# A change to a kernel

A Trainium2 kernel in raw Bass. Each change is traced through the code before it is run; then its result is given, and at the end why.

## The inputs

The reference program's inputs, by name, type and shape:

~~~text
L0_attn_x: float32 [1, 2048, 128]
L0_attn_w_down_q: float32 [64, 128]
L0_attn_w_down_kv: float32 [64, 128]
L0_attn_w_up_q: float32 [1024, 64]
L0_attn_w_up_k: float32 [1024, 64]
L0_attn_w_up_v: float32 [1024, 64]
L0_attn_w_out: float32 [128, 1024]
L0_attn_ln_scale: float32 [128]
L0_attn_ln_bias: float32 [128]
L0_ffn_Wg: float32 [16, 128]
L0_ffn_W1: float32 [16, 128, 128]
L0_ffn_b1: float32 [16, 128]
L0_ffn_W2: float32 [16, 128, 128]
L0_ffn_b2: float32 [16, 128]
L0_ffn_W3: float32 [16, 128, 128]
L0_ffn_b3: float32 [16, 128]
L1_attn_W_dkv: float32 [128, 32]
L1_attn_W_uk: float32 [32, 512]
L1_attn_W_uv: float32 [32, 512]
L1_attn_W_dq: float32 [128, 64]
L1_attn_W_uq: float32 [64, 512]
L1_attn_W_qr: float32 [64, 256]
L1_attn_W_kr: float32 [128, 32]
L1_attn_W_out: float32 [512, 128]
L1_attn_idx_wq: float32 [128, 256]
L1_attn_idx_wk: float32 [128, 64]
L1_attn_idx_w: float32 [4]
L1_attn_raw_delta: float32 [16]
L1_ffn_t_emb: float32 [4, 128]
L1_ffn_sw1: float32 [128, 256]
L1_ffn_sb1: float32 [256]
L1_ffn_sw3: float32 [128, 256]
L1_ffn_sb3: float32 [256]
L1_ffn_sw2: float32 [256, 128]
L1_ffn_sb2: float32 [128]
L1_ffn_w1: float32 [8, 128, 128]
L1_ffn_b1: float32 [8, 128]
L1_ffn_w2: float32 [8, 128, 128]
L1_ffn_b2: float32 [8, 128]
~~~

## The kernel

This version passes the check below. Parts that the changes do not touch are left out, as marked.

~~~python
import math
from contextlib import ExitStack
import numpy as np
import concourse.bass as bass
from concourse import mybir
F32 = mybir.dt.float32
F16 = mybir.dt.float16
BF16 = mybir.dt.bfloat16
U16 = mybir.dt.uint16
U32 = mybir.dt.uint32
ALU = mybir.AluOpType
ACT = mybir.ActivationFunctionType
AX = mybir.AxisListType
P = 128
T = 2048
NT = T // P
D = 128
CH = 512
NCH = T // CH
LN_EPS = 1e-5
H0 = 16
DH0 = 64
# ... lines 23 to 27 left out
ROUTE_SCALE = 2.5
H1 = 8
DH1 = 64
CKV = 32
CQ = 64
ROPE1 = 32
HALF1 = ROPE1 // 2
NIDX = 4
KTS = 96
LW = 64
FAR = KTS - LW
SCALE1 = float((DH1 + ROPE1) ** -0.5)
E1 = 8
HS = 256
HR = 128
class Order:
    def __init__(self, eng, sem):
        self.eng, self.sem, self.n = eng, sem, 0
    def mark(self, ins):
        ins.then_inc(self.sem, 1)
        self.n += 1
    def wait(self):
        self.eng.wait_ge(self.sem, self.n)
    def link(self, ins):
        self.mark(ins)
        self.wait()
def inverse_root(dve, own, work, var_ready, std_ready, k):
    stats, mv, var, std, rec, t, rstd = work
    dve.wait_ge(std_ready, k + 1)
    own.link(dve.reciprocal(rec[:], std[:]))
    own.link(dve.tensor_tensor(t[:], rec[:], rec[:], ALU.mult))
    own.link(dve.tensor_tensor(t[:], t[:], var[:], ALU.mult))
    own.link(dve.tensor_scalar(t[:], t[:], -0.5, 1.5, ALU.mult, ALU.add))
    own.link(dve.tensor_tensor(rstd[:], rec[:], t[:], ALU.mult))
def layer_norm(dve, own, src, dst, work, var_ready, std_ready, k, normed=None):
# ... lines 63 to 72 left out
        ins = dve.tensor_scalar(dst[:, i, :], src[:, i, :], mv[:, i, 0:1], rstd[:, i:i + 1], ALU.subtract, ALU.mult)
# ... lines 74 to 79 left out
def norm_work(sb, tag):
    return (sb(f"stats{tag}", [P, NT, 6], F32), sb(f"mv{tag}", [P, NT, 2], F32),
            *(sb(f"{n}{tag}", [P, NT], F32) for n in ("var", "std", "rec", "newton", "rstd")))
def allocators(nc, ctx):
    return (lambda n, s, d: ctx.enter_context(nc.sbuf_tensor(n, s, d)),
            lambda n, s, d: ctx.enter_context(nc.psum_tensor(n, s, d)),
            lambda n: ctx.enter_context(nc.semaphore(n)))
def latents(nc, dram, x, ident, keep):
    with ExitStack() as ctx:
        sb, ps, sem = allocators(nc, ctx)
# ... lines 90 to 97 left out
        work = norm_work(sb, "0")
# ... lines 99 to 122 left out
            def _(act):
                def high_half(i):
                    w = keep[weights[i]]
                    act.wait_ge(w_in[i % 2], 16 * (i // 2 + 1))
                    act.activation(w[:], stage[i % 2][:, 0:w.shape[1]], ACT.Copy).then_inc(w_high, 1)
                high_half(0)
                high_half(1)
                for k in range(2):
                    act.wait_ge(var0, k + 1)
                    act.activation(work[3][:], work[2][:], ACT.Sqrt).then_inc(std0, 1)
                for i in range(2, len(weights)):
                    high_half(i)
# ... lines 135 to 164 left out
            def _(pool):
                for i, w in enumerate(weights):
                    cols = slice(0, keep[w].shape[1])
                    pool.wait_ge(w_high, i + 1)
                    pool.tensor_tensor(keep[w][LAT0:P, :], stage[i % 2][LAT0:P, cols], keep[w][LAT0:P, :],
                                       ALU.subtract).then_inc(w_split, 1)
                pool.wait_ge(xh_ready, 1)
                pool.wait_ge(w_split, len(weights))
                pool.tensor_tensor(x[:], x[:], xa[:], ALU.add)
# ... lines 174 to 191 left out
KPAIR = KT0 // 2
STEPS = NCH * KPAIR
ALL = H0 * STEPS
QT = CH // P
VW = 2 * DH0 + 1
LAG = 4
SLOTS = 5
WIDE = 3
SCORES = 3
AUX = 3
ROPED = 4
QRING = 4
def rope_at(kind, h, c):
    g = NCH * h + c
    if kind == "k":
        return max(STEPS * (h - 1) - 5 + KPAIR * c, 1) if h else -24 + c
    return max(KPAIR * g - 17, -9 if g == 1 else 0) if g else -25
def aux_units():
    plan = []
    for h in range(H0):
        for c in range(NCH):
            g, end = NCH * h + c, KPAIR * (NCH * h + c + 1) + LAG
            for kind in "kq":
                plan += [(rope_at(kind, h, c), "rope", (kind, h, c, part)) for part in range(2)]
            plan += [(KPAIR * g - 12.5 + n / 2, "max", (g, n)) for n in range(NCH * QT)]
            plan += [(KPAIR * g - 3.5, "shift", g), (end, "norm", g)]
            plan += [(end + 1.5, "turn", g), (end + 3, "out", g)] if h % 2 else []
        plan += [(STEPS * h - 15 + 2 * i, "v", (h, i)) for i in range(2)]
    return sorted(plan, key=lambda w: w[0])
def in_step(plan, st):
    if st < 0:
        return [w[1:] for w in plan if w[0] < 0]
    if st == ALL:
        return [w[1:] for w in plan if w[0] >= ALL]
    return [w[1:] for w in plan if st <= w[0] < st + 1]
def heads(nc, dram, x, keep):
    with ExitStack() as ctx:
        sb, ps, sem = allocators(nc, ctx)
# ... lines 230 to 258 left out
        def chunk(kind, h, c):
            return (ka[h % 2], kb[h % 2], slice(c * CH, (c + 1) * CH)) if kind == "k" else (
                qa[(NCH * h + c) % QRING], qb[(NCH * h + c) % QRING], slice(0, CH))
        with nc.Block() as block:
            @block.gpsimd
            def _(pool):
                def rope_low(r):
                    kind, h, c = ropes[r]
                    a, b, cols = chunk(kind, h, c)
                    dst = a if kind == "k" else b
                    pool.wait_ge(hi_ready, r + 1)
                    pool.tensor_tensor(dst[0:LAT0, cols], roped[r % ROPED][0:LAT0, :], a[0:LAT0, cols], ALU.subtract
                                       ).then_inc(lo_ready, 1)
                def low_half(n):
                    slot, wide = n % SLOTS, n % WIDE
                    pool.wait_ge(probs_ready, 2 * n + 2)
                    pool.tensor_tensor(probs_lo[:, slot], probs[:, wide], probs_hi[:, slot], ALU.subtract
                                       ).then_inc(low_ready, 1)
# ... lines 277 to 285 left out
                def high_halves(r):
                    kind, h, c = ropes[r]
                    a, b, cols = chunk(kind, h, c)
                    act.wait_ge(aux_free, unit_no["rope", (kind, h, c, 1)] + 1)
                    if kind == "k":
                        act.activation(b[0:LAT0, cols], roped[r % ROPED][0:LAT0, :], ACT.Copy)
                    act.activation(a[:, cols], roped[r % ROPED][:], ACT.Copy).then_inc(hi_ready, 1)
                def exponentials(n):
                    slot, wide = n % SLOTS, n % WIDE
                    if n >= SLOTS:
                        act.wait_ge(probs_used, n - SLOTS + 1)
                    if n >= WIDE:
                        act.wait_ge(low_ready, n - WIDE + 1)
                    for i in range(2):
                        tile = 2 * n + i
                        bank = scores[tile % SCORES][:]
                        act.wait_ge(scores_ready, tile + 1)
                        act.activation(probs_hi[:, slot, i], bank, ACT.Exp, scale=float(DH0) ** -0.5)
                        act.activation(probs[:, wide, i], bank, ACT.Exp, scale=float(DH0) ** -0.5).then_inc(probs_ready, 1)
# ... lines 305 to 312 left out
            def _(dve):
# ... lines 314 to 355 left out
                def negated_maxima(g):
                    dve.wait_ge(aux_free, unit_no["max", (g, NCH * QT - 1)] + 1)
                    dve.tensor_reduce(shift[g % 2][:], part_max[g % 2][:], AX.X, ALU.max, negate=True
                                      ).then_inc(shift_ready, 1)
                def normalise(g):
                    sums = acc[g % 2][:, 0:QT * (DH0 + 1)].rearrange("p (t c) -> p t c", c=DH0 + 1)
                    c, m = g % NCH, g // NCH % 2
                    dve.wait_ge(probs_used, KPAIR * (g + 1))
                    dve.reciprocal(inv[g % 2][:].unsqueeze(2), sums[:, :, DH0:DH0 + 1]).then_inc(inv_ready, 1)
                    dve.wait_ge(inv_ready, g + 1)
                    dve.tensor_tensor(heads_out[:, QT * c:QT * c + QT, m, :], sums[:, :, 0:DH0],
                                      inv[g % 2][:].unsqueeze(2).broadcast_to([P, QT, DH0]), ALU.mult
                                      ).then_inc(norm_ready, 1)
# ... lines 369 to 379 left out
            def _(pe):
                def fill(kind, arg):
# ... lines 382 to 425 left out
                    ins.then_inc(aux_full, 1)
                def score(n, i):
                    g, h, tile = n // KPAIR, n // STEPS, 2 * n + i
                    if n % KPAIR == 0 and i == 0:
# ... lines 430 to 478 left out
        sb, _, sem = allocators(nc, ctx)
# ... lines 480 to 495 left out
    def turn():
        for c in range(NCH):
            if c >= 2:
                pe.wait_ge(added, c - 1)
            for j in range(4):
                t = 4 * c + j
                ins = pe.transpose(bank[c % 2][:, j * P:(j + 1) * P], yT[:, t * P:(t + 1) * P], ident[:])
            ins.then_inc(turned, 1)
    def add():
        for c in range(NCH):
            dve.wait_ge(turned, c + 1)
            rows = x[:, 4 * c:4 * c + 4, :].rearrange("p t d -> p (t d)")
            dve.tensor_tensor(rows, rows, bank[c % 2][:], ALU.add).then_inc(added, 1)
    return turn if dve is None else add
RING0 = 4
BIAS_AT = 2
DOWN_LAG = 3
def layer0_experts(nc, dram, x, ident):
    with ExitStack() as ctx:
        sb, ps, sem = allocators(nc, ctx)
# ... lines 516 to 540 left out
        work = norm_work(sb, "1")
# ... lines 542 to 555 left out
        def every_expert(eng, body):
            for e in range(RING0):
                body(e, e, True)
            with eng.Fori(1, E0 // RING0 - 1) as quad:
                for m in range(RING0):
                    body(quad * RING0 + m, m, True)
            for m in range(RING0):
                body(E0 - RING0 + m, m, m + 2 < RING0)
        SMALL = 3
        with nc.Block() as block:
# ... lines 566 to 569 left out
                def load(e, m):
                    for j, n in enumerate(("e0_w1", "e0_w3", "e0_w2")):
                        sp.dma_start(w[m][:, j, :], dram[n][bass.ds(e, 1), :, :].rearrange("a d i -> (a d) i")
                                     ).then_inc(w_in[m], 16)
                    sp.dma_start(b13[m][:], dram["e0_b13"][bass.ds(e, 1), :, :].rearrange("a i j -> (a i) j")
                                 ).then_inc(w_in[m], 16)
                def expert(e, m, ahead):
                    if not known(e, RING0):
                        sp.wait_ge(down_full, (e - RING0 + 1) * NCH)
                    load(e, m)
# ... lines 580 to 594 left out
                def split(e, m):
                    act.wait_ge(w_in[m], (e - m) * (64 // RING0) + 64)
                    if not known(e, RING0):
                        act.wait_ge(down_full, (e - RING0 + 1) * NCH)
                    act.activation(w_hi[m][:], w[m][:], ACT.Copy).then_inc(w_hi_ready, 1)
                def high(n, c):
                    act.wait_ge(hid_ready, n + 1)
                    if not known(n, NCH):
                        act.wait_ge(down_full, n - NCH + 1)
                    act.activation(hid_hi[c][:], hid[c % 2][:], ACT.Copy).then_inc(hi_ready, 1)
# ... lines 605 to 632 left out
                def split(e, m):
                    pool.wait_ge(w_hi_ready, e + 1)
                    pool.tensor_tensor(w_lo[m][:], w[m][:], w_hi[m][:], ALU.subtract).then_inc(w_lo_ready, 1)
                def expert(e, m, ahead):
                    for c in range(NCH):
                        n = e * NCH + c
                        pool.wait_ge(hi_ready, n + 1)
                        if not known(n, NCH):
                            pool.wait_ge(down_full, n - NCH + 1)
                        pool.tensor_tensor(hid_lo[c][:], hid[c % 2][:], hid_hi[c][:], ALU.subtract
                                           ).then_inc(lo_ready, 1)
                        if c == 1 and ahead:
                            split(e + 2, (m + 2) % RING0)
# ... lines 646 to 653 left out
                def top8(values):
                    for t in range(NT):
                        own.mark(dve.max(top[:, t, :], values[:, t, :]))
                    own.wait()
                    for t in range(NT):
                        own.mark(dve.max_index(at[:, t, :], top[:, t, :], values[:, t, :]))
                    own.wait()
                    own.link(dve.tensor_copy(atf[:], at[:]))
                def mark(mask, n, count):
                    places = iota[:, 0:n].unsqueeze(1).broadcast_to([P, NT, n])
                    for k in range(count):
                        own.link(dve.tensor_tensor(hit[:, :, 0:n] if k else mask, places,
                                                   atf[:, :, k:k + 1].broadcast_to([P, NT, n]), ALU.is_equal))
                        if k:
                            own.link(dve.tensor_tensor(mask, mask, hit[:, :, 0:n], ALU.add))
# ... lines 669 to 687 left out
                def add_biases():
                    for c in range(NCH):
                        dve.wait_ge(bias_full, c + 1)
                        rows = x[:, 4 * c:4 * c + 4, :].rearrange("p t d -> p (t d)")
                        dve.tensor_tensor(rows, rows, bank[c % 2][:], ALU.add).then_inc(bias_added, 1)
                    dve.wait_ge(bias_added, NCH)
                def add_down(n, c, e):
                    dve.wait_ge(down_full, n + 1)
                    if not (isinstance(n, int) and n < NCH):
                        dve.wait_ge(down_added, n - NCH + 1)
                    for j in range(4):
                        t = 4 * c + j
                        ins = dve.scalar_tensor_tensor(x[:, t, :], down[c % 2][:, j, :], s[:, t, bass.ds(e, 1)],
                                                       x[:, t, :], ALU.mult, ALU.add)
                    ins.then_inc(down_added, 1)
# ... lines 703 to 719 left out
            def _(pe):
# ... lines 721 to 749 left out
                def put_down(n, c, m):
                    pe.wait_ge(lo_ready, n + 1)
                    if not known(n, 2):
                        pe.wait_ge(down_added, n - 1)
                    for j in range(4):
                        tokens, out = slice(j * P, (j + 1) * P), down[c % 2][:, j, :]
                        pe.matmul(out, hid_hi[c][:, tokens], w_hi[m][:, 2, :], start=True, stop=False)
                        pe.matmul(out, hid_hi[c][:, tokens], w_lo[m][:, 2, :], start=False, stop=False)
                        ins = pe.matmul(out, hid_lo[c][:, tokens], w_hi[m][:, 2, :], start=False, stop=True)
                    ins.then_inc(down_full, 1)
                def expert(e, m, ahead):
                    pe.wait_ge(w_lo_ready, e + 1)
                    for c in range(NCH):
# ... lines 763 to 768 left out
                        for j, out in ((0, up[c % 2]), (1, gate[c % 2])):
                            pe.matmul(out[:], w_hi[m][:, j, :], xn_hi[:, cols], start=True, stop=False)
                            pe.matmul(out[:], w_hi[m][:, j, :], xn_lo[:, cols], start=False, stop=False)
                            ins = pe.matmul(out[:], w_lo[m][:, j, :], xn_hi[:, cols], start=False, stop=True)
                        ins.then_inc(up_full, 1)
                        if not known(n, DOWN_LAG):
# ... lines 775 to 780 left out
KW = CKV + ROPE1
QW = 2 * ROPE1 + CKV
NQ = H1 * ROPE1
GROUP = 16
NG = P // GROUP
HALF = NG // 2
WIN = 2 * P
SC = WIN + P
SPIN = 2
SOFT = 4
def index_width(t):
    return KTS if t == 0 else t * P + P - LW
def rotate(eng, own, dst, mu, cos, sin, turned, swapped):
    own.mark(eng.tensor_tensor(turned, mu, cos, ALU.mult))
    lo, hi = slice(0, HALF1), slice(HALF1, ROPE1)
    last = lambda ap, cols: ap[(slice(None),) * (ap.ndim - 1) + (cols,)]
    own.mark(eng.tensor_tensor(last(swapped, lo), last(mu, hi), last(sin, lo), ALU.mult))
    own.mark(eng.tensor_tensor(last(swapped, hi), last(mu, lo), last(sin, hi), ALU.mult))
    own.wait()
    return eng.tensor_tensor(dst, turned, swapped, ALU.add)
def projections1(nc, dram, x, ident, keep):
    with ExitStack() as ctx:
        sb, ps, sem = allocators(nc, ctx)
        xnT = sb("a1_xnT", [P, T], F32)
        wkvr = sb("wkvr", [P, KW], F32)
        wdq = sb("a1_wdq", [P, CQ], F32)
        wuq = sb("wuq", [DH1, H1, CQ], F32)
# ... lines 808 to 820 left out
        cqT = spare[0:CQ, :]
        near_key = spare[:, 0:NT * KW].rearrange("p (t k) -> p t k", k=KW)
        work = norm_work(sb, "2")
        bank = [ps(f"a1_bank{i}", [P, CH], F32) for i in range(4)]
# ... lines 825 to 837 left out
        jobs += [("nout", i) for i in range(2)] + [("near", c) for c in range(NCH)]
        by_vector = lambda kind, i: kind in ("ki", "qi") or (kind == "q" and i % 2 == 1)
        free_no = {j: n + 1 for n, j in enumerate(j for j in jobs if not by_vector(*j))}
        hi_no = {j: n + 1 for n, j in enumerate(j for j in jobs if j[0] in ("ki", "qi"))}
        low_no = {j: n + 1 for n, j in enumerate(j for j in jobs if by_vector(*j))}
        PARTS = 1 + NT // SOFT
# ... lines 844 to 848 left out
        with nc.Block() as block:
            @block.sync
            def _(sp):
                for dst, src in loads:
                    sp.dma_start(dst if isinstance(dst, bass.AP) else dst[:], dram[src]).then_inc(w_in, 16)
                sp.wait_ge(keep["rows_ready"], 1)
                sp.dma_start(keep["table"].rearrange("(t p) d -> p t d", p=P), rows[:]).then_inc(keep["table_out"], 16)
                sp.wait_ge(keep["table_out"], 16)
            @block.scalar
            def _(act):
                act.wait_ge(var, 1)
                act.activation(work[3][:], work[2][:], ACT.Sqrt).then_inc(std, 1)
                def drain(n):
                    kind, i = jobs[n]
                    src = bank[n % 4]
                    copies = {
# ... lines 865 to 875 left out
                        "nout": lambda: [(nout[:, 4 * i:4 * i + 4, :],
                                          src[0:CKV, :].rearrange("c (h n) -> c h n", h=4))],
                        "near": lambda: [(near[:, P + i * CH:P + (i + 1) * CH], src[0:KW, :])],
                    }
                    kv = src[:].rearrange("p (t k) -> p t k", k=KW)
                    act.wait_ge(full, n + 1)
                    for out, in_ in copies[kind]():
                        ins = act.activation(out, in_, ACT.Copy, scale=SCALE1 if kind == "wqq" else 1.0)
                    ins.then_inc(hi_ready if kind in ("ki", "qi") else free, 1)
                for n, job in enumerate(jobs):
                    if job[0] in ("ki", "qi") or job in free_no:
                        drain(n)
                    for k in begin.get(job, []):
                        act.wait_ge(free, free_no[("q", SOFT * k - 2) if k else ("kv", 1)])
                        if k:
# ... lines 891 to 893 left out
                        act.activation(soft(e, k), soft(e, k), ACT.Exp, scale=-1.0).then_inc(e_ready, 1)
                    for k in finish.get(job, []):
                        act.wait_ge(u_ready, k + 1)
                        act.activation(soft(u, k), soft(u, k), ACT.Ln).then_inc(ln_ready, 1)
            @block.vector
            def _(dve):
# ... lines 900 to 902 left out
                def new_keys():
                    dve.wait_ge(mu_ready, 1)
                    dve.tensor_copy(rows[:, :, CKV:], mu_k[:]).then_inc(keep["rows_ready"], 1)
                    dve.wait_ge(w_in, len(loads) * 16)
                    own.mark(dve.tensor_copy(near_key[:, :, ROPE1:], rows[:, :, 0:CKV]))
                    rotate(dve, own, near_key[:, :, 0:ROPE1], mu_k[:], cos_k[:], sin_k[:], soft(e, 0), soft(u, 0)
                           ).then_inc(near_ready, 1)
                for n, (kind, i) in enumerate(jobs):
# ... lines 911 to 916 left out
                    elif kind == "qi":
                        low = qi[DH1:, i // NCH, (i % NCH) * CH:(i % NCH + 1) * CH]
                        dve.wait_ge(hi_ready, hi_no[kind, i])
                        dve.tensor_tensor(low, src[DH1:, :], low, ALU.subtract).then_inc(low_free, 1)
                    elif kind == "q" and i % 2:
                        dve.wait_ge(full, n + 1)
                        dve.tensor_copy(QN[:, i, :, ROPE1:ROPE1 + CKV],
                                        src[:, 0:H1 * CKV].rearrange("p (h c) -> p h c", h=H1))
                        dve.tensor_copy(QN[:, i, :, 0:ROPE1], src[:, H1 * CKV:].rearrange("p (h r) -> p h r", h=H1)
                                        ).then_inc(low_free, 1)
                    for k in begin.get((kind, i), []):
                        dve.wait_ge(e_ready, k + 1)
                        own.link(dve.tensor_scalar(soft(u, k), soft(e, k), 1.0, None, ALU.add))
                        dve.scalar_tensor_tensor(soft(e, k), soft(u, k), -1.0, soft(e, k), ALU.add, ALU.subtract
                                                 ).then_inc(u_ready, 1)
                    for k in finish.get((kind, i), []):
                        dve.wait_ge(ln_ready, k + 1)
                        own.link(dve.tensor_tensor(soft(u, k), soft(u, k), soft(e, k), ALU.subtract))
                        dve.scalar_tensor_tensor(pre(k), pre(k), 0.0, soft(u, k), ALU.max, ALU.add
                                                 ).then_inc(mu_ready, 1)
                        if k == 0:
                            new_keys()
            @block.tensor
            def _(pe):
                def fill(n):
# ... lines 942 to 953 left out
                    elif kind == "kv":
                        for j in range(8):
                            t = 8 * i + j
                            ins = mm(b[:, j * KW:(j + 1) * KW], xnT[:, t * P:(t + 1) * P], wkvr[:])
                    elif kind == "cq":
                        ins = mm(b[0:CQ, :], wdq[:], xnT[:, cols])
# ... lines 960 to 972 left out
                    else:
                        for j in range(4):
                            ins = pe.transpose(b[0:KW, j * P:(j + 1) * P], near_key[:, 4 * i + j, :], ident[:])
                    ins.then_inc(full, 1)
                for n, (kind, i) in enumerate(jobs):
                    if n < NCH:
                        pe.wait_ge(normed, n + 1)
                    if n == NCH:
                        pe.wait_ge(w_in, len(loads) * 16)
                        pe.wait_ge(free, NCH)
                    if (kind, i) == ("q", 0):
                        pe.wait_ge(free, free_no["wqq", 0])
                    if (kind, i) == ("near", 0):
                        pe.wait_ge(near_ready, 2)
                    fill(n)
RING = 3
PLACES = 6
A_SLOT = 24
EARLY = 3
EARLY_SLOTS = A_SLOT - 2
RANK_SLOTS = NT * NG + NG
RANK_OPS = 1 + 3 * (FAR // 8)
RANK_FIXED = 64
Q_SLOTS = (0, 3, 4, 7)
def index_schedule():
    slots = {}
    steps = []
    for n in range(NT + 1):
        idx = [("idx", n, i) for i in range(len(index_chunks(n)) * NIDX)] if n < NT else []
        rank = [("rank", n - 1, i) for i in range(RANK_OPS)] if n else []
        work = [w for i in range(len(idx) + len(rank)) for w in (idx[i:i + 1] + rank[i:i + 1])]
        if n < EARLY:
            for i, w in enumerate(work):
                slots.setdefault((n * len(work) + i) * EARLY_SLOTS // (EARLY * len(work)), []).append(w)
        else:
            steps += work
    cost = lambda w: (index_width(w[1]) if w[0] == "rank" else 0 if w[2] % NIDX == 0 else
                      min(CH, index_width(w[1]) - w[2] // NIDX * CH)) + RANK_FIXED
    total, done, shares = sum(map(cost, steps)), 0, RANK_SLOTS - EARLY_SLOTS
    slot, scored = 0, {}
    for w in steps:
        slot = max(slot, done * shares // total)
        if w[0] == "idx":
            scored[w[1]] = slot
        else:
            slot = max(slot, scored.get(w[1], -1) + 1)
        slots.setdefault(EARLY_SLOTS + slot, []).append(w)
        done += cost(w)
    return slots
def selected_schedule(slot, ranking):
    j = slot - A_SLOT
    group = lambda kind, j: [(kind, j // NG, j % NG)] if 0 <= j < NT * NG else []
    before = [w[1:] for w in ranking.get(slot - 1, []) if w[0] == "idx"]
    t, c, y = j // NG, (j + 1) // NG - 1, (j + 1) // NG - 2
    sums = {2: [("p", c, 0)], 3: [("p", c, 2), ("p", c, 4)], 4: [("ctx", c, 0)], 6: [("p", c, 1), ("p", c, 3)],
            7: [("p", c, 5), ("ctx", c, 1)]}
    work = [("relu", *w) for w in before]
    work += group("score", j - 1)
    work += [("q", 0, i) for i in range(4)] if j == 0 else []
    work += [("y", y, 0)] if (j + 1) % NG == 0 and 0 <= y < NT else []
    work += group("far", j) + group("max", j - 2) + group("exp", j - 3)
    work += [("q", t + 1, Q_SLOTS.index(j % NG))] if j % NG in Q_SLOTS and 0 <= t < NT - 1 else []
    work += group("den", j - 4) + group("norm", j - 5)
    work += sums.get((j + 1) % NG, []) if 0 <= c < NT else []
    work += [("sum", *w) for w in before]
    work += ranking.get(slot, [])
    work += [("spin", k, 0) for k in range(NT // SPIN)] if j == -2 else []
    ahead = j + 2
    work += [("keys", ahead // NG, ahead % NG // HALF)] if ahead % HALF == 0 and 0 <= ahead < NT * NG else []
    return work
def index_chunks(t):
    return [(lo, min(lo + CH, index_width(t))) for lo in range(0, index_width(t), CH)]
def selected_attention(nc, dram, x, ident, keep):
    with ExitStack() as ctx:
        sb, ps, sem = allocators(nc, ctx)
        rows, QN, near, nout, qi, ki_hi, ki_lo, mask = (
            keep[n] for n in ("rows", "queries", "near_keys", "nout", "qi", "ki_hi", "ki_lo", "mask"))
        index = [sb(f"index{i}", [P, T], F32) for i in range(2)]
        relu = [sb(f"relu{i}", [P, CH], F32) for i in range(1, NIDX)]
        top = sb("a1_top", [P, 8], F32)
        place = sb("place", [P, FAR], U32)
        placeT = [sb(f"placeT{i}", [P, FAR], U32) for i in range(PLACES)]
        far = [sb(f"far{i}", [P, 32, KW], F32) for i in range(RING)]
        turned = sb("far_turned", [P, 16, ROPE1], F32)
        swapped = sb("far_swapped", [P, 16, ROPE1], F32)
        angle = far[RING - 1][:].rearrange("p i k -> p (i k)").rearrange("p (a t r) -> p a t r", a=4, t=NT)
        qT = [sb(f"qT{i}", [KW, 2, 32, 4, H1], F32) for i in range(2)]
        farT = sb("farT", [KW, 2, 4, P], F32)
        probs = sb("a1_probs", [P, NG, SC], F32)
        probsT = sb("a1_probsT", [P, 3, NG, P], F32)
        biggest = sb("biggest", [P, NG], F32)
        den = sb("a1_den", [P, NG], F32)
        ctxT = sb("ctxT", [CKV, H1, P], F32)
        score = [ps(f"a1_score{i}", [P, CH], F32) for i in range(3)]
        turn = [ps(f"a1_turn{i}", [P, CH], F32) for i in range(2)]
        idx = [ps(f"a1_idx{i}", [P, CH], F32) for i in range(2)]
        ctxp = ps("a1_ctx", [CKV, CH], F32)
        (idx_full, relu_ready, summed, own_sem, place_ready, keys_ready, turn_full, turn_free, score_full, first_ready,
         shift_ready, exp_ready, den_ready, normed, ctx_full, ctx_copied) = (sem("a1_" + n) for n in (
             "idx_full", "relu_ready", "summed", "own2", "place_ready", "keys_ready", "turn_full", "turn_free",
             "score_full", "first_ready", "shift_ready", "exp_ready", "den_ready", "normed_p", "ctx_full", "ctx_copied"))
        far_in = [[sem(f"far_in{i}{half}") for half in range(2)] for i in range(RING)]
        mask_in, y_added, angles_in, queries_ready = (sem(n) for n in ("mask_in", "y_added", "angles_in",
                                                                       "queries_ready"))
        sums_done = lambda n: n - (n + NIDX - 1) // NIDX
        ranking = index_schedule()
        schedule = [w for slot in range(A_SLOT + (NT + 1) * NG) for w in selected_schedule(slot, ranking)]
        TURNS = ("q", "far", "p", "y")
        order = [w for w in schedule if w[0] in TURNS]
        turn_no = {w: n + 1 for n, w in enumerate(order)}
        free_no = {w: n + 1 for n, w in enumerate(w for w in order if w[0] != "y")}
        idx_no = {w: n + 1 for n, w in enumerate(w for w in schedule if w[0] == "idx")}
        with nc.Block() as block:
            @block.sync
            def _(sp):
                for j, n in enumerate(("cos_q", "sin_q", "cos_near", "sin_near")):
                    sp.dma_start(angle[:, j], dram[n]).then_inc(angles_in, 16)
                sp.wait_ge(score_full, NG)
                sp.dma_start(mask[:], dram["mask"]).then_inc(mask_in, 16)
            @block.gpsimd
            def _(pool):
                pool.wait_ge(keep["table_out"], 16)
                for t in range(NT):
                    m = t % RING
                    pool.wait_ge(place_ready, t + 1)
                    if t == RING - 1:
                        pool.wait_ge(queries_ready, 2 * NT // SPIN)
                    if t >= RING:
                        pool.wait_ge(ctx_full, 2 * (t - RING + 1))
                    for i in range(32):
                        pool.indirect_dma_start(far[m][:, i, :], None, keep["table"],
                                                bass.IndirectOffsetOnAxis(ap=placeT[t % PLACES][:, i:i + 1], axis=0)
                                                ).then_inc(far_in[m][i // 16], 16)
            @block.scalar
            def _(act):
                def empty_turn(kind, t, i):
                    n = turn_no[kind, t, i]
                    src = turn[n % 2]
                    act.wait_ge(turn_full, n)
                    if kind == "q":
                        if t >= 2:
                            act.wait_ge(score_full, (t - 1) * NG)
                        heads = slice(4 * (i % 2), 4 * (i % 2) + 4)
                        ins = act.activation(qT[t % 2][:, i // 2, :, :, heads].rearrange("k i a h -> k h a i"),
                                             src[0:KW, :].rearrange("k (h a i) -> k h a i", h=4, a=4), ACT.Copy)
                    elif kind == "far":
                        if NG * t + i >= 2:
                            act.wait_ge(score_full, NG * t + i - 1)
                        ins = act.activation(farT[:, i % 2, :, :], src[0:KW, :].rearrange("k (i l) -> k i l", i=4),
                                             ACT.Copy)
                    elif kind == "p":
                        if t >= 1:
                            act.wait_ge(ctx_full, 2 * (t - 1) + i % 2 + 1)
                        ins = act.activation(probsT[:, i // 2, HALF * (i % 2):HALF * (i % 2) + HALF, :],
                                             src[:].rearrange("p (g l) -> p g l", g=HALF), ACT.Copy)
                    ins.then_inc(turn_free, 1)
                for kind, t, i in schedule:
                    if kind in TURNS and kind != "y":
                        empty_turn(kind, t, i)
                    elif kind == "relu":
                        n = idx_no["idx", t, i]
                        lo, hi = index_chunks(t)[i // NIDX]
                        act.wait_ge(idx_full, n)
                        h, values = i % NIDX, index[t % 2][:, lo:hi]
                        if h and n > NIDX:
                            act.wait_ge(summed, sums_done(n - NIDX))
                        elif h == 0 and t >= 2 and i == 0:
                            act.wait_ge(place_ready, t - 1)
                        act.activation(relu[h - 1][:, 0:hi - lo] if h else values, idx[n % 2][:, 0:hi - lo], ACT.Relu
                                       ).then_inc(relu_ready, 1)
                        if h == 0:
                            act.wait_ge(relu_ready, n)
                            act.activation(values, values, ACT.Copy, scale=keep["idx_w"][:, 0:1]
                                           ).then_inc(first_ready, 1)
                    elif kind == "exp":
                        n = t * NG + i
                        act.wait_ge(shift_ready, n + 1)
                        if t >= 1 and i % HALF == 0:
                            act.wait_ge(turn_full, turn_no["p", t - 1, 4 + i // HALF])
                        act.activation(probs[:, i, :], score[n % 3][:, 0:SC], ACT.Exp, bias=biggest[:, i:i + 1],
                                       accum_out=den[:, i:i + 1]).then_inc(exp_ready, 1)
                    elif kind == "norm":
                        row = probs[:, i, :]
                        act.wait_ge(den_ready, t * NG + i + 1)
                        act.activation(row, row, ACT.Copy, scale=den[:, i:i + 1]).then_inc(normed, 1)
                    elif kind == "ctx":
                        act.wait_ge(ctx_full, 2 * t + i + 1)
                        if t >= 1:
                            act.wait_ge(turn_full, turn_no["y", t - 1, 0])
                        half = ctxT[:].rearrange("c h (a i) -> c i a h", a=4)[:, 16 * i:16 * i + 16]
                        sums = ctxp[:].rearrange("c (i a h) -> c i a h", a=4, h=H1)
                        for a in range(4):
                            ins = act.activation(half[:, :, a], sums[:, :, a], ACT.Copy)
                        ins.then_inc(ctx_copied, 1)
            @block.vector
            def _(dve):
                own = Order(dve, own_sem)
                def rank(t, i):
# ... lines 1171 to 1177 left out
                    elif i % 3 == 1:
                        own.wait()
                        own.mark(dve.max(top[:], values))
                    elif i % 3 == 2:
                        own.wait()
# ... lines 1183 to 1186 left out
                    else:
# ... lines 1188 to 1192 left out
                        dve.transpose(placeT[t % PLACES][:], place[:]).then_inc(place_ready, 1)
                for kind, t, i in schedule:
                    if kind == "rank":
                        rank(t, i)
# ... lines 1197 to 1210 left out
                    elif kind == "keys":
                        m = t % RING
                        dve.wait_ge(far_in[m][i], (t // RING + 1) * 256)
                        every = lambda ap: ap[:].unsqueeze(1).broadcast_to([P, 16, ROPE1])
                        part = far[m][:, 16 * i:16 * i + 16, CKV:]
                        if t or i:
                            dve.wait_ge(keys_ready, 2 * t + i)
# ... lines 1218 to 1221 left out
                    elif kind == "spin":
# ... lines 1223 to 1226 left out
                        for i, first in enumerate((ROPE1 + CKV, 0)):
# ... lines 1228 to 1231 left out
                            rotate(dve, own, QN[:, tiles, :, first:first + ROPE1], mu_q, cos, sin, *buffers
                                   ).then_inc(queries_ready, 1)
                    elif kind == "max":
                        n = t * NG + i
                        dve.wait_ge(score_full, n + 1)
                        if t >= 1:
                            dve.wait_ge(exp_ready, n - NG + 1)
                        dve.tensor_reduce(biggest[:, i:i + 1], score[n % 3][:, 0:SC], AX.X, ALU.max, negate=True
                                          ).then_inc(shift_ready, 1)
                    elif kind == "y":
                        n = turn_no[kind, t, i]
                        dve.wait_ge(turn_full, n)
                        dve.tensor_tensor(x[:, t, :], x[:, t, :], turn[n % 2][:, 0:P], ALU.add).then_inc(y_added, 1)
                    elif kind == "den":
                        dve.wait_ge(exp_ready, t * NG + i + 1)
                        dve.reciprocal(den[:, i:i + 1], den[:, i:i + 1]).then_inc(den_ready, 1)
            @block.tensor
            def _(pe):
                def fill_turn(kind, t, i):
                    n = turn_no[kind, t, i]
                    b = turn[n % 2]
                    before = order[n - 3] if n > 2 else None
                    if before and before[0] == "y":
                        pe.wait_ge(y_added, before[1] + 1)
                    elif before:
                        pe.wait_ge(turn_free, free_no[before])
                    if kind == "q" and i == 0:
                        pe.wait_ge(queries_ready, 2 * (t // SPIN) + 2)
                    if kind == "far" and i % HALF == 0:
                        pe.wait_ge(keys_ready, 2 * t + i // HALF + 1)
                    if kind == "p":
                        pe.wait_ge(normed, t * NG + HALF * (i % 2 + 1))
                    if kind == "y":
                        pe.wait_ge(ctx_copied, 2 * t + 2)
                    for j in range(4):
                        out = b[:, j * P:(j + 1) * P]
                        if kind == "q":
                            first = (i // 2) * ROPE1
                            ins = pe.transpose(out[0:KW, :], QN[:, t, 4 * (i % 2) + j, first:first + KW], ident[:])
                        elif kind == "far":
                            ins = pe.transpose(out[0:KW, :], far[t % RING][:, 4 * i + j, :], ident[:])
                        elif kind == "p":
                            g = HALF * (i % 2) + j
                            ins = pe.transpose(out, probs[:, g, (i // 2) * P:(i // 2 + 1) * P], ident[:])
                    if kind == "y":
                        for h in range(H1):
                            ins = pe.matmul(b[:, 0:P], ctxT[:, h, :], nout[:, h, :], start=(h == 0),
                                            stop=(h == H1 - 1))
                    ins.then_inc(turn_full, 1)
                def scores(t, g):
                    n = t * NG + g
                    b = score[n % 3]
                    pe.wait_ge(turn_free, max(free_no["q", t, 3], free_no["far", t, g]))
                    if n >= 3:
                        pe.wait_ge(exp_ready, n - 2)
                    if t == 1 and g == 0:
                        pe.wait_ge(mask_in, 16)
                    pe.matmul(b[:, 0:SC], keep["unit"][:].bitcast(BF16), mask[:, g, :].bitcast(BF16), start=True,
                              stop=False, skip_group_check=True)
                    pe.matmul(b[:, 0:WIN], qT[t % 2][:, 0, 4 * g:4 * g + 4].rearrange("k i a h -> k (i a h)"),
                              near[:, t * P:t * P + WIN], start=False, stop=False, skip_group_check=True)
                    for j in range(4):
                        ins = pe.matmul(b[32 * j:32 * j + 32, WIN:SC], qT[t % 2][:, 1, 4 * g + j].rearrange("k a h -> k (a h)"),
                                        farT[:, g % 2, j, :], start=False, stop=(j == 3), skip_group_check=True)
                    ins.then_inc(score_full, 1)
                def sums(t, c):
                    pe.wait_ge(turn_free, free_no["p", t, 4 + c])
                    if t >= 1 or c:
                        pe.wait_ge(ctx_copied, 2 * t + c)
                    out = ctxp[:]
                    parts = [1] if t == 0 else [0, 1]
                    for part in parts:
                        pe.matmul(out, rows[:, t - 1 + part, 0:CKV],
                                  probsT[:, part, HALF * c:HALF * c + HALF, :].rearrange("p g l -> p (g l)"),
                                  start=(part == parts[0]), stop=False, skip_group_check=True)
                    for i in range(16 * c, 16 * c + 16):
                        cols = slice((i % 4) * 32, (i % 4 + 1) * 32)
                        ins = pe.matmul(ctxp[:, (i % 16) * 32:(i % 16 + 1) * 32], far[t % RING][:, i, 0:CKV],
                                        probsT[:, 2, i // 4, cols], start=False, stop=(i % 16 == 15),
                                        skip_group_check=True)
                    ins.then_inc(ctx_full, 1)
                for kind, t, i in schedule:
                    if kind in TURNS:
                        fill_turn(kind, t, i)
                    elif kind == "score":
                        scores(t, i)
                    elif kind == "ctx":
                        sums(t, i)
                    elif kind == "idx":
                        n = idx_no[kind, t, i]
# ... lines 1322 to 1325 left out
                        if n > 2:
                            pe.wait_ge(relu_ready, n - 2)
                        pe.matmul(out, qi[:, h, queries], ki_hi[:, lo:hi], start=True, stop=False)
                        pe.matmul(out, qi[0:DH1, h, queries], ki_lo[:, lo:hi], start=False, stop=True
                                  ).then_inc(idx_full, 1)
def layer1_attention(nc, dram, x, ident):
    with ExitStack() as ctx:
        sb, _, sem = allocators(nc, ctx)
        keep = {
            "rows": sb("rows", [P, NT, KW], F32),
            "queries": sb("queries", [P, NT, H1, QW], F32),
            "near_keys": sb("near_keys", [KW, P + T], F32),
            "nout": sb("nout", [CKV, H1, D], F32),
            "qi": sb("qi", [P, NIDX, T], F16),
# ... lines 1340 to 1343 left out
            "cap": sb("cap", [P, P], F32),
            "mask": sb("mask", [P, NG, SC], U16),
            "unit": sb("unit", [P, P], U16),
            "cos_far": sb("cos_far", [P, ROPE1], F32),
# ... lines 1348 to 1355 left out
PRIME = 11
HASH_OFF = 7919
CLASS = T // E1
KS = HS // P
CLASS_EXPERTS = [[(r * PRIME + k * HASH_OFF) % E1 for k in range(TOPK1)] for r in range(E1)]
def layer1_experts(nc, dram, x, ident):
    with ExitStack() as ctx:
        sb, ps, sem = allocators(nc, ctx)
# ... lines 1364 to 1379 left out
        work = norm_work(sb, "3")
# ... lines 1381 to 1392 left out
        SHARED = NCH * KS
        ROUTED = E1 * TOPK1
        with nc.Block() as block:
            @block.sync
            def _(sp):
                for dst, src in loads:
                    sp.dma_start(dst[:], dram[src]).then_inc(w_in, 16)
                rows = dram["out"].rearrange("(t p) d -> p t d", p=P)
                for c in range(NCH):
                    sp.wait_ge(out_ready, c + 1)
                    sp.dma_start(rows[:, 4 * c:4 * c + 4, :], x[:, 4 * c:4 * c + 4, :]).then_inc(out_done, 16)
                sp.wait_ge(out_done, NCH * 16)
# ... lines 1405 to 1426 left out
            def _(dve):
# ... lines 1428 to 1431 left out
                def shared_out(c):
                    dve.wait_ge(hid_used, (c + 1) * KS)
                    dve.tensor_scalar(yT[:, c * CH:(c + 1) * CH], down[c % 2][:], sb2[:], 0.5, ALU.add, ALU.mult
                                      ).then_inc(down_read, 1)
                for n in range(SHARED):
# ... lines 1437 to 1439 left out
                    dve.scalar_tensor_tensor(hid[n % 2][:], gate[n % 2][:], sb13[:, 1, n % KS:n % KS + 1],
                                             silu[n % 2][:], ALU.add, ALU.mult).then_inc(hid_ready, 1)
                    if n >= KS and n % KS == 0:
                        shared_out(n // KS - 1)
                shared_out(NCH - 1)
# ... lines 1445 to 1453 left out
            def _(pe):
# ... lines 1455 to 1478 left out
                def fall(n):
# ... lines 1480 to 1483 left out
                    else:
# ... lines 1485 to 1487 left out
                        w, width = w2[:, CLASS_EXPERTS[r][k], :], CLASS
                    if k == 0 and out >= 2:
                        pe.wait_ge(down_read, out - 1)
                    ins = pe.matmul(down[out % 2][:, 0:width], w, hid[n % 2][:, 0:width], start=(k == 0),
# ... lines 1492 to 1500 left out
def build(nc, dram):
    with ExitStack() as ctx:
        sb, _, _ = allocators(nc, ctx)
        x = sb("x", [P, NT, D], F32)
        ident = sb("ident", [P, P], F32)
        layer0_attention(nc, dram, x, ident)
        layer0_experts(nc, dram, x, ident)
        layer1_attention(nc, dram, x, ident)
        layer1_experts(nc, dram, x, ident)
def tables():
# ... lines 1511 to 1517 left out
    t["cos0"] = np.ascontiguousarray(np.tile(cos, (4, 1)))
    t["sin0"] = np.ascontiguousarray(np.tile(np.concatenate([-sin, sin], 0), (2, 1)))
    theta = (1.0 / 10000.0 ** (2.0 * np.arange(HALF1, dtype=f32) / f32(ROPE1))).astype(np.float64)
    place = np.arange(T)
    def turn(steps, scale=1.0):
        c, s = scale * np.cos(np.outer(steps, theta)), scale * np.sin(np.outer(steps, theta))
        return np.concatenate([c, c], 1).astype(f32), np.concatenate([-s, s], 1).astype(f32)
# ... lines 1525 to 1528 left out
    t["cos_far"], t["sin_far"] = (np.tile(v, (4, 1)) for v in turn(LW + np.arange(FAR)))
# ... lines 1530 to 1543 left out
    t["iota"] = np.tile(np.arange(E0, dtype=f32), (P, 1))
    return t
def layouts(a):
# ... lines 1547 to 1549 left out
    def up(w, order):
        w = w.reshape(H0, DH0, LAT0)[:, order, :].transpose(2, 0, 1)
        return twice(twice(w, 2).reshape(LAT0, H0 * P), 0)
    m = {
# ... lines 1554 to 1578 left out
        "idx_w": np.tile(a["L1_attn_idx_w"], (P, 1)),
# ... lines 1580 to 1591 left out
def kernel(**inputs):
# ... lines 1593 to 1598 left out
    for name, a in host.items():
        a = np.ascontiguousarray(a)
        arrays["in_" + name] = a
        dram[name] = nc.dram_tensor("in_" + name, a.shape, mybir.dt.from_np(a.dtype), kind="ExternalInput").ap()
    dram["out"] = nc.dram_tensor("out_0", (T, D), F32, kind="ExternalOutput").ap()
    dram["key_table"] = nc.dram_tensor("key_table", (T, KW), F32, kind="Internal").ap()
# ... lines 1605 to 1608 left out
~~~

## The check

Each version is built for the chip and then run in the instruction-level simulator with its race detector on. The run must end, and the outputs must be finite and agree with the reference within bounds. A version can fail by a data race, a semaphore race, a deadlock, NaN or inf, wrong values, a read of memory that it has not written, or a refusal by the build. The simulator fills memory that was never written with NaN and refuses most reads of bytes that still belong to an earlier tile.

## Change 1, to the kernel above

~~~diff
--- before.py
+++ after.py
@@ -1023,17 +1023,17 @@
     j = slot - A_SLOT
     group = lambda kind, j: [(kind, j // NG, j % NG)] if 0 <= j < NT * NG else []
     before = [w[1:] for w in ranking.get(slot - 1, []) if w[0] == "idx"]
-    t, c, y = j // NG, (j + 1) // NG - 1, (j + 1) // NG - 2
+    t, c, y = j // NG, j // NG - 1, j // NG - 2
     sums = {2: [("p", c, 0)], 3: [("p", c, 2), ("p", c, 4)], 4: [("ctx", c, 0)], 6: [("p", c, 1), ("p", c, 3)],
             7: [("p", c, 5), ("ctx", c, 1)]}
     work = [("relu", *w) for w in before]
-    work += group("score", j - 1)
+    work += group("score", j - 2)
     work += [("q", 0, i) for i in range(4)] if j == 0 else []
-    work += [("y", y, 0)] if (j + 1) % NG == 0 and 0 <= y < NT else []
-    work += group("far", j) + group("max", j - 2) + group("exp", j - 3)
+    work += [("y", y, 0)] if j % NG == 0 and 0 <= y < NT else []
+    work += group("far", j) + group("max", j - 3) + group("exp", j - 4)
     work += [("q", t + 1, Q_SLOTS.index(j % NG))] if j % NG in Q_SLOTS and 0 <= t < NT - 1 else []
-    work += group("den", j - 4) + group("norm", j - 5)
-    work += sums.get((j + 1) % NG, []) if 0 <= c < NT else []
+    work += group("den", j - 5) + group("norm", j - 6)
+    work += sums.get(j % NG, []) if 0 <= c < NT else []
     work += [("sum", *w) for w in before]
     work += ranking.get(slot, [])
     work += [("spin", k, 0) for k in range(NT // SPIN)] if j == -2 else []
@@ -1057,7 +1057,7 @@
         swapped = sb("far_swapped", [P, 16, ROPE1], F32)
         angle = far[RING - 1][:].rearrange("p i k -> p (i k)").rearrange("p (a t r) -> p a t r", a=4, t=NT)
         qT = [sb(f"qT{i}", [KW, 2, 32, 4, H1], F32) for i in range(2)]
-        farT = sb("farT", [KW, 2, 4, P], F32)
+        farT = sb("farT", [KW, 3, 4, P], F32)
         probs = sb("a1_probs", [P, NG, SC], F32)
         probsT = sb("a1_probsT", [P, 3, NG, P], F32)
         biggest = sb("biggest", [P, NG], F32)
@@ -1076,7 +1076,7 @@
                                                                        "queries_ready"))
         sums_done = lambda n: n - (n + NIDX - 1) // NIDX
         ranking = index_schedule()
-        schedule = [w for slot in range(A_SLOT + (NT + 1) * NG) for w in selected_schedule(slot, ranking)]
+        schedule = [w for slot in range(A_SLOT + (NT + 1) * NG + 1) for w in selected_schedule(slot, ranking)]
         TURNS = ("q", "far", "p", "y")
         order = [w for w in schedule if w[0] in TURNS]
         turn_no = {w: n + 1 for n, w in enumerate(order)}
@@ -1116,9 +1116,10 @@
                         ins = act.activation(qT[t % 2][:, i // 2, :, :, heads].rearrange("k i a h -> k h a i"),
                                              src[0:KW, :].rearrange("k (h a i) -> k h a i", h=4, a=4), ACT.Copy)
                     elif kind == "far":
-                        if NG * t + i >= 2:
-                            act.wait_ge(score_full, NG * t + i - 1)
-                        ins = act.activation(farT[:, i % 2, :, :], src[0:KW, :].rearrange("k (i l) -> k i l", i=4),
+                        n = NG * t + i
+                        if n >= 3:
+                            act.wait_ge(score_full, n - 2)
+                        ins = act.activation(farT[:, n % 3, :, :], src[0:KW, :].rearrange("k (i l) -> k i l", i=4),
                                              ACT.Copy)
                     elif kind == "p":
                         if t >= 1:
@@ -1292,7 +1293,7 @@
                               near[:, t * P:t * P + WIN], start=False, stop=False, skip_group_check=True)
                     for j in range(4):
                         ins = pe.matmul(b[32 * j:32 * j + 32, WIN:SC], qT[t % 2][:, 1, 4 * g + j].rearrange("k a h -> k (a h)"),
-                                        farT[:, g % 2, j, :], start=False, stop=(j == 3), skip_group_check=True)
+                                        farT[:, n % 3, j, :], start=False, stop=(j == 3), skip_group_check=True)
                     ins.then_inc(score_full, 1)
                 def sums(t, c):
                     pe.wait_ge(turn_free, free_no["p", t, 4 + c])
~~~

### Trace

1. Hunks in diff order.
 - `selected_schedule`: `c` and `y` come from `j // NG`. `score` moves from `j - 1` to `j - 2`; `max`, `exp`, `den` and `norm` each move one slot later; the `y` test becomes `j % NG == 0`; `sums` is keyed by `j % NG`. `far`, `q`, `keys`, `spin`, `idx` and `rank` stay.
 - `farT`: two slots become three, `[KW, 3, 4, P]`.
 - `schedule`: one more slot.
 - ACT `far`: wait `score_full >= n - 2` from n = 3, write slot `n % 3`.
 - PE `scores`: reads `farT[:, n % 3, j, :]`.

2. New slot numbers, with n = 8t + g: `far` at n, `score` at n+2, `max` n+3, `exp` n+4, `den` n+5, `norm` n+6. For tile c, `p` 0 is at 8(c+1)+2, `p` 2 and 4 at +3, `ctx` 0 at +4, `p` 1 and 3 at +6, `p` 5 and `ctx` 1 at +7, and `y` at 8(c+2). ACT, DVE and PE walk the same list, so a wait on an earlier entry cannot form a cycle. Only waits on later entries need special care.

3. Are the new names sound? In `empty_turn`, `src = turn[n % 2]` and `act.wait_ge(turn_full, n)` run before `n = NG * t + i` rebinds n, and the increment is `ins.then_inc(turn_free, 1)`, which does not use n. In `scores`, `n = t * NG + g` already exists. Writer and reader therefore agree: `far` (0,0) writes slot 0, (0,3) slot 0, (1,0) with n = 8 slot 2, (15,7) with n = 127 slot 1.

4. Is a `farT` slot overwritten early? For n = 3, slot 0 was read by score 0, and `act.wait_ge(score_full, n - 2)` asks for 1, which is score 0's increment. For n = 127 it asks for 125, so scores 0 to 124 are done, and 124 % 3 = 1 is the slot concerned. The increment hangs on the last matmul of the score, and the Trainium skill's tensor engine page says matmuls complete in program order. Score n waits for `free_no["far", t, g]` before it reads. Both directions are ordered. Score n-3 is at slot n-1, before `far` n, so this wait looks backward.

5. Does the `qT` wait still look backward? `q` (t,0) sits at slot 8(t-1) and waits `act.wait_ge(score_full, (t - 1) * NG)`, so for t = 2 it is at slot 8 and wants 8 increments. Score 7 is now at slot 9. This is a forward wait, so ACT stalls until PE reaches slot 9. What PE needs to get there must be followed.
 - In slot 8 PE fills `far` 8 and `q` (2,0). Around there `order` reads `far` 7, `q` (1,3), `far` 8, `q` (2,0). The fill of `q` (2,0) waits for `q` (1,3), emptied by ACT in slot 7.
 - Score 7 waits for `far` 7 and `q` (0,3), both freed earlier, and for `exp_ready >= 5`, which is exp 4 at slot 8. Inside the slot, `group("exp", j - 4)` is added before the `q` entry, so ACT issues exp 4 ahead of the stall. Exp 4 needs max 4, at slot 7.
 - `idx` entries in slot 8 wait for `relu_ready` n-2. The relus of slot 7's entries stand at the front of slot 8 on ACT, ahead of `q`. Lines 1322 to 1325 are left out and are not judged.
 - Score 7 is tile 0, so the `mask_in` wait does not apply to it.
 PE reaches score 7 without anything ACT holds behind `q`.

6. The same stall at a middle and the last trip. At t = 9, slot 64, `y` (6) comes first, then `far` 64, then `q` (9,0). The fill of `q` waits for `y_added >= 7`. DVE does that in slot 64 after `turn_full`; PE's `y` needs `ctx_copied >= 14`, from `ctx` (6,1) at slot 63 on ACT. Score 63 needs exp 60, at slot 64 before `q`. At t = 15, slot 112, score 111 at slot 113 needs exp 108 at slot 112. No cycle appears, and `(t - 1) * NG` still covers every score of tile t-2.

7. Score banks: score n+3 is at n+5 and waits for `exp_ready >= n + 1`, exp n at n+4. Max n precedes exp n through `shift_ready`. Both readers are finished before the bank is written, and max and exp never touch that bank together.

8. `probs` reuse: exp (t,0) is at 8t+4 and waits for the fill of `p` (t-1,4), at 8t+3. Exp (t,4) at 8t+8 waits for `p` (t-1,5) at 8t+7. In PE order `p` 4 follows 0 and 2, and `p` 5 follows 1 and 3, so all transposes of each half are covered. `p` (t,0) at 8t+10 needs four norms, the last at 8t+9; `p` (t,1) at 8t+14 needs norm 7 at 8t+13.

9. Context: `ctx` (t,0) on PE at 8t+12 needs `p` (t,4) at 8t+11. On ACT it needs the `y` of t-1, at 8(t+1), which is earlier. `y` (t) at 8t+16 follows `ctx` (t,1) at 8t+15. The parity of `turn` and all wait numbers are rebuilt from `order`, so moving `y` next to `q` (.,0) changes no hard-coded count.

10. Gather: pool for t waits for `ctx_full` 2(t-2), reached at slot 8(t-2)+7 = 8t-9. `keys` (t,0) asks for the data at 8t-2. The ring is released seven slots ahead. The pieces of `placeT` and of `rank` lie in left-out lines and are not guessed at.

11. Is the tail complete? The range now ends at slot 160, which is j = 136. Norm 127 is j = 133, `p` (15,1) j = 134, `ctx` (15,1) j = 135, and `y` (15) needs j = 136, giving 136 // 8 - 2 = 15. The extra slot is exactly what `y` (15) requires. For j below 8, c and y are negative, and both guards drop them.

12. Space in bytes per partition.
 - Kept: x 8192, ident 512, rows 4096, queries 49152, near 8704, nout 4096, qi 16384, cap 512, mask 6144, unit 256, cos_far 128, making 98176.
 - Local: index 16384, relu 6144, top 32, place 128, placeT 768, far 24576, turned and swapped 4096, qT 16384, farT 6144, probs 12288, probsT 12288, biggest and den 64, ctxT 4096, making 103392.
 - Printed sum 201568. `ki_hi` and `ki_lo` are declared in left-out lines; as fp16 rows of T they would add 8192, `sin_far` 128 and `idx_w` 16, giving 209904. The skill's SBUF page leaves about 208 KiB, 212992 bytes. About 3 KiB would remain; the undeclared rest prevents an exact total, but nothing printed exceeds the limit.

13. Weighing. The riskiest new access is the ACT write of `qT` at `q` (t,0), whose wait now points one slot ahead. It is closed by the exp entry standing before `q` in its slot, together with score's own `pe.wait_ge(exp_ready, n - 2)`. The `farT` ring closes by `act.wait_ge(score_full, n - 2)`. The residual risks are space and the hidden `idx` lines. The forecast is that the version passes.

Verdict before the run: it passes the check (chance of passing: 88 in 100).

### Result

The version deadlocked.

~~~text
DeadlockException: Deadlock detected!
simulate(): machine quiescent with 15 timeline(s) still parked — deadlock:
  Core 0: ACT waits for PE, PE waits for ACT.
  The program has branches, so an instruction said to be still to come may never run.
  Core 0: ACT is stuck at I-36719 (Activation, kernel.py:1116): a1_score_full (Sem186) is 63 and must be >= 64. PE I-41489 (Matmult, kernel.py:1295) would add 1, but comes 10 instructions after I-41477, where PE is stuck; 64 more instructions would add to it.
  Core 0: PE is stuck at I-41477 (Matmult, kernel.py:1329): a1_relu_ready (Sem179) is 109 and must be >= 110. ACT I-36724 (Activation, kernel.py:1142) would add 1, but comes 3 instructions after I-36719, where ACT is stuck; 50 more instructions would add to it.
  Core 0: SP is stuck at I-43400 (EventSemaphore, just 
~~~

## Trying a fix

ACT stands at the `q` (9,0) wait, `score_full >= (t - 1) * NG` = 64, and has 63. PE stands at an `idx` matmul wanting `relu_ready >= n - 2` = 110, so n = 112, the last `idx` of tile 12 (16 + 32 + 48 + 16). That PE wait likely rests on a slot with three or more `idx` entries: relu 110 then stands at the front of the next slot, behind `q` on ACT. `q` (9,0) is in slot 64, but `group("score", j - 2)` moved score 63 to slot 65, behind slot 64's `idx` entries on PE. Each engine waits for the other. The SP line is cut. `q` (t,0) must follow score 8(t-1)-1 in the list. Moving its slot from 0 to 1 does that for every tile and keeps the new score distance.

~~~diff
--- before.py
+++ after.py
@@ -994,5 +994,5 @@
 RANK_OPS = 1 + 3 * (FAR // 8)
 RANK_FIXED = 64
-Q_SLOTS = (0, 3, 4, 7)
+Q_SLOTS = (1, 3, 4, 7)
 def index_schedule():
     slots = {}
~~~

In slot 8(t-1)+1 the score entry now precedes `q` (t,0), so ACT waits backward, as before the change. `q` (t,3) stays at 8(t-1)+7, ahead of score (t,0) at 8t+2. Turn numbers and parity are rebuilt from `order`, and `Q_SLOTS` has no other printed user. Space does not change. The remaining risk is another cycle through a crowded `idx` slot or a left-out wait; the moved `y` is the likeliest place, but it seems to need seven `idx` entries in a slot. Chance of passing: 88 in 100.

The patched version passed the check.

The run confirms the cure in the simulator; the patched version was not run on a chip. `q` (t,0) for t >= 1 gives up one slot of lead; the shift and the three-slot `farT` stay. "For every tile" is too wide: tile 0's entries come from `if j == 0` and do not move, and they do not wait for `score_full`. "Likely" can go: the printed `index_schedule` puts the three `idx` entries in one slot.

## Why change 1 failed

The rule comes from the code's waits and order: a wait on work that another engine reaches later in the shared list is safe only if nothing that engine must pass first waits for work behind the stalled entry. Before the change `group("score", j - 1)` stood ahead of `q` in the same slot, and ahead of that slot's `idx` entries, so the wait looked backward.

The slot can be counted. At the last three `idx` entries of tile 12, `done` is 161536, 161664 and 161792; with `total` 278208 and 114 shares each gives share 66, slot 22 + 66 = 88, which is j = 64. Entry 109, before the last rank operation between them, lies in slot 87, so its relu stands at the head of slot 88, ahead of `q`.

The Trainium skill gives ScalarE a strict FIFO, and says TensorE pulls only weight loads ahead. A chip would likely hang too; not run.

The trace in hindsight. Step 6 is false, and step 5's argument holds the gap behind it, though step 5's conclusion is true for its own slot 8, which the run got past. Step 5 correctly saw that `q` now waits forward. It then settled the `idx` waits with "The relus of slot 7's entries stand at the front of slot 8 on ACT", which leaves out a slot with three `idx` entries. The third waits for a relu of its own slot's entries, which ACT issues one slot later. By step 2's own test, that is a second forward wait.

Step 6 took t = 9, slot 64, the very place of the failure, and wrote "No cycle appears" without listing that slot's `idx` entries, though `index_schedule`, `index_chunks` and `cost` are printed.

The left-out lines did not hide the fault: `pe.wait_ge(relu_ready, n - 2)` is printed, and step 5 itself named that wait. Step 13's closure by exp and `exp_ready` covers only score's own waits, not the PE entries queued ahead of the score. The `farT` ring in step 4 stands.

To carry over. When a pipeline shift turns one engine's wait into a forward wait, list every instruction of the other engine up to and including the one that makes the awaited increment, and check whether any waits, directly or through a third engine, for work queued behind the stalled one. Where a computed schedule fills the slots, count its entries in each stalled slot.
